# A change to a kernel

A Trainium2 kernel in raw Bass. Each change is traced through the code before it is run; then its result is given, and at the end why.

## The inputs

From the reference program:

~~~python
kernel_name = 'mk_audio_tower_d1_tok_aud1d512_r4_067c72'
~~~

The reference program's inputs, by name, type and shape:

~~~text
x: float32 [32, 40000]
L0_ffn_Wq: float32 [512, 128]
L0_ffn_bq: float32 [512]
L0_ffn_ln_g: float32 [64]
L0_ffn_ln_b: float32 [64]
L0_ffn_keys0: float32 [64, 32]
L0_ffn_keys1: float32 [64, 32]
L0_ffn_expert_down: float32 [4096, 128]
L0_ffn_expert_up: float32 [4096, 128]
~~~

## The kernel

This version passes the check below. Parts that the changes do not touch are left out, as marked.

~~~python
from contextlib import ExitStack
import numpy as np
import concourse.bass as bass
from concourse import mybir
F32 = mybir.dt.float32
BF16 = mybir.dt.bfloat16
I32 = mybir.dt.int32
U32 = mybir.dt.uint32
ALU = mybir.AluOpType
ACT = mybir.ActivationFunctionType
AX = mybir.AxisListType
D = 128
B, LEN = 32, 40000
NF = LEN // D + 1
TAIL = LEN - (NF - 1) * D
PAIRS = B // 2
PT = 2 * NF
NT = 5
START = [0, 128, 256, 384, PT - 128]
NTILES = PAIRS * NT
CH = [(0, 128), (128, 128), (256, NF - 256)]
H, QD, HALF, KEYS, TOP = 8, 64, 32, 64, 16
CAND = [(0, 1, 16, 0), (1, 1, 8, 16), (2, 2, 5, 24), (4, 4, 3, 34), (8, 8, 1, 46)]
NC = 54
NC8 = 38
FOLD = [(slice(34, 38), 0, 12), (slice(38, 42), 0, 8), (slice(42, 46), 0, 4), (slice(50, 54), 0, 4),
        (slice(46, 50), 1, 4), (slice(32, 34), 1, 12)]
NX, NY = 32, 4
NS = 4
NG, NQ = 4, 32
PICKED = -1000.0
SHIFT = 64.0
BASE = 768.0
RSQRT_MAGIC = float(0x5F3759DF)
RING = [0, 1, 0, 1, 2]
F_USES = [
# ... lines 37 to 39 left out
READ = {"VAR": ("stat_full", 1, 1), "ST0": ("stdT_full", 2, 1), "ST1": ("stdT_full", 2, 2)}
for _b in range(2):
    READ[f"xT{_b}"] = ("xT_copied", 2, _b + 1)
    READ[f"hc{_b}"] = ("hcs_full", 2, _b + 1)
    READ[f"xnT{_b}"] = ("xnT_copied", 2, _b + 1)
    READ[f"O{_b}"] = ("h2c_full", 2, _b + 1)
    READ[f"VT{_b}"] = ("vt_full", 2, _b + 1)
    READ[f"hT{_b}"] = ("hidTn_full", 2, _b + 1)
    for _c in range(3):
# ... lines 49 to 51 left out
def ring_use(k, t):
    return 2 * k + t // 2 if t < NT - 1 else k
def after(eng, sem, value):
    if isinstance(value, int) and value <= 0:
        return
    eng.wait_ge(sem, value)
def exists(k, t, lag):
    return not isinstance(k, int) or 0 <= NT * k + t - lag < NTILES
def build(nc, x, Wq, bq, ln_g, ln_b, keys0, keys1, down, up, ident_d, dct_d, indc_d, sel_d, row8_d, sel3_d, out):
    h2_dram = nc.dram_tensor("h2_scratch", [B * NF, D], F32).ap()
    out_rows = out.rearrange("b f d -> (b f) d")
    ctx = ExitStack()
    with ctx:
        def sb(name, shape, dt=F32):
            return ctx.enter_context(nc.sbuf_tensor(name, shape, dt))
        def pb(name, shape):
            return ctx.enter_context(nc.psum_tensor(name, shape, F32))
        def sem(name):
            return ctx.enter_context(nc.semaphore(name))
# ... lines 71 to 74 left out
        indc = sb("indc", [128, 5, 40])
        cneg64 = sb("cneg64", [128, 1])
        cpick = sb("cpick", [128, 1])
        cquart = sb("cquart", [128, 1])
        cdig = sb("cdig", [128, NS])
        c15 = sb("c15", [128, 86])
        WcT = sb("WcT", [128, 512])
        WK = sb("WK", [128, 1024])
        bKs = sb("bKs", [81, 1024], BF16)
        WB = indc[:, 4, 24:40]
# ... lines 85 to 97 left out
        KB = sb("KB", [128, 256])
        DT = sb("DT", [128, 128])
# ... lines 100 to 102 left out
        hcs = sb("hcs", [128, 2, 3, D + 1])
        xns = sb("xns", [128, 2, 3, D + 1])
        xnT = xT
        E = sb("E", [128, 2, 3, NF])
        h2c = sb("h2c", [128, 2, 3, D])
        h2n = sb("h2n", [128, 2, 3, D])
        hid = sb("hid", [128, 2, 3, D])
        hidTn = sb("hidTn", [128, PT])
        hidT = sb("hidT", [128, NT, 128])
        sq = sb("sq", [128, 4, PT])
        statT = sb("statT", [40, PT])
        rden = sb("rden", [128, 6])
        ss = [sb(f"ss{i}", [128, 6]) for i in (1, 2)]
        root_x, root_xh, root_y, root_a = (sb(f"root_{w}", [128, 86]) for w in ("x", "xh", "y", "a"))
        sv = [root_x[:, 80:86], sb("sv2", [128, 6])]
        sxh = [root_xh[:, 80:86], sb("sxh2", [128, 6])]
        sy = [root_y[:, 80:86], sb("sy2", [128, 6])]
        n2, rn = root_x[:, 0:80], root_y[:, 0:80]
        sa = sb("sa", [128, 40])
        v3 = sb("v3", [128, 40])
        xh3 = sb("xh3", [128, 40])
        y3 = sb("y3", [128, 40])
# ... lines 125 to 157 left out
        alpha = sb("alpha", [128, 3, 2, 128, NQ], BF16)
        WD = sb("WD", [128, 3, 3 * NY, NQ])
        ws = sb("ws", [128, NY, NQ])
        GL = sb("GL", [128, NY, NT, NQ])
        G = sb("G", [128, NY, NQ])
# ... lines 163 to 189 left out
        SC = pb("SC", [128, 1024])
        U = pb("U", [128, 512])
        EB = pb("EB", [128, 512])
        STE = EB[:, 0:256]
        QB = [pb(f"QB{i}", [128, 512]) for i in range(2)]
        FO = QB[1][:, 384:512]
        FB = [pb(f"FB{i}", [128, 512]) for i in range(2)]
        names = """loaded head_loaded xin_zeroed zeroed wqT_full bmean_full wmean_full wcT_full bqc_in_full gbq_full bm_half bqT_full kss_part
            kseed_full knewton kn_full kbT_full dT_full weights_ready x_full xT_copied ss1_full sv1 seed1_full
            newton1 xn_full xnT_copied e_full rden_full h2c_full ss2_full sv2 seed2_full newton2 h2_full
            hid_full hidTn_full sq_full v3_full seed3_full newton3 std_full stdT_full hidT_full
            inner_full gelu_full gl_full hcs_full scores_full sraw_full eb_full
            halves_full vs_full cs_full idxf_full ci_full c2_full zexp_full m_full wexp_full zs_full
# ... lines 203 to 211 left out
        def f_use(name):
            bank = 0 if name in F_USES[0] else 1
            return bank, F_USES[bank].index(name)
        def f_claim(eng, name, j):
            b, i = f_use(name)
            what, per, at = READ[F_USES[b][i - 1]]
            after(eng, s[what], per * (j if i else j - 1) + at)
            return FB[b]
        def f_wait(eng, name, j):
            b, i = f_use(name)
            eng.wait_ge(f_full[b], len(F_USES[b]) * j + i + 1)
            return FB[b]
# ... lines 224 to 233 left out
            def pair(k, fronts):
                for t in range(NT):
                    for p in range(4):
                        slot(k, t, p)
                        if fronts > 0:
                            front(k + 1, t, p)
                        if fronts > 1 and t == NT - 1 and p >= 2:
                            front(k + 2, -1, p)
# ... lines 242 to 277 left out
            def front(j, t, p):
                if (t, p) == (2, 0):
                    if not isinstance(j, int) or j + 1 < PAIRS:
                        load_x(j + 1)
                if (t, p) in ((2, 1), (2, 2)):
                    b = p - 1
                    row = (2 * j + b) * NF
                    sp.wait_ge(s["h2_full"], 2 * j + b + 1)
                    sp.dma_start(h2_dram[bass.ds(row, 256), :].rearrange("(c p) d -> p c d", c=2),
                                 h2n[:, b, 0:2, :]).then_inc(h2_stored[b], 16)
                    sp.dma_start(h2_dram[bass.ds(row + 256, NF - 256), :],
                                 h2n[0:NF - 256, b, 2, :]).then_inc(h2_stored[b], 16)
# ... lines 290 to 316 left out
            def transposes(name, j, src, rows_done):
                b = int(name[-1])
                bank = f_claim(pe, name, j)
                rows_done()
                for c, (st, n) in enumerate(CH):
                    last = nc.tensor.transpose(bank[:, st:st + n], src[0:n, b, c, 0:D], ident[0:n, 0:n])
                last.then_inc(f_full[f_use(name)[0]], 1)
# ... lines 324 to 392 left out
            def inner(k):
                pe.wait_ge(s["sraw_full"], NT * k + NT)
                for y in range(NY):
                    at = 160 * y if y < 3 else 512
                    for g in range(NG):
                        w = DT[:, y:128:NY]
                        last = mm(SC[32 * g:32 * g + 32, at:at + 160], w, hidT[:, :, NQ * g:NQ * g + NQ], start=True, stop=True)
                last.then_inc(s["inner_full"], 1)
            def scores(k1, t1):
                pe.wait_ge(s["hidT_full"], k1 + 1)
                pe.wait_ge(s["stdT_full"], 2 * k1 + 2)
                after(pe, s["sraw_full"], NT * k1 + t1)
                after(pe, s["gelu_full"], k1)
                for half in range(2):
                    cols = slice(512 * half, 512 * half + 512)
                    mm(SC[:, cols], hidT[:, t1, :], WK[:, cols], start=True, stop=False)
                    last = mm(SC[:, cols], stdT[:, t1, :], bKs[:, cols], start=False, stop=True)
                last.then_inc(s["scores_full"], 1)
            def rows(src, eye, dst, end):
                for a in range(2):
                    last = mm(dst[:, 128 * a:128 * a + 128], src[:, 16 * a:16 * a + 16, :].rearrange("p c h -> p (c h)"),
                              eye[:], start=(a == 0), stop=False, skip_group_check=True)
                for i, (cells, a, row) in enumerate(FOLD):
                    w = H * (cells.stop - cells.start)
                    last = mm(dst[8 * row:8 * row + w, 128 * a:128 * a + 128],
                              src[:, cells, :].rearrange("p c h -> p (c h)"), eye[:], start=False,
                              stop=(end and i == len(FOLD) - 1), skip_group_check=True)
                return last
            def less(buf, i):
                return mm(U[:, 0:256], minusb[:], wp[:, buf, i, :], start=False, stop=(i == 1), skip_group_check=True)
# ... lines 423 to 505 left out
        def _(act):
            A = nc.scalar.activation
            def setup():
                act.wait_ge(s["kbT_full"], 1)
                A(KB[:], SC[:, 0:256], ACT.Copy).then_inc(s["weights_ready"], 1)
                act.wait_ge(s["dT_full"], 1)
                A(DT[:], QB[0][:, 0:128], ACT.Copy).then_inc(s["weights_ready"], 1)
                act.wait_ge(s["bqT_full"], 1)
                A(bqc[:], QB[1][:, 0:4], ACT.Copy).then_inc(s["weights_ready"], 1)
                A(identb[:], ident[:], ACT.Copy).then_inc(s["identb_full"], 1)
                A(minusb[:], ident[:], ACT.Copy, scale=-1.0).then_inc(s["identb_full"], 1)
                act.wait_ge(s["weights_ready"], 5)
                act.wait_ge(s["zeroed"], 2)
                A(sel3b[:].rearrange("p j n -> p (j n)"), sel3[:], ACT.Copy).then_inc(s["identb_full"], 1)
            def squares(dst, src, over, b, done):
                for c, (st, n) in enumerate(CH):
                    last = A(over[0:n, b, c, 0:D], src(c, n), ACT.Square, accum_out=dst[0:n, 3 * b + c:3 * b + c + 1])
                last.then_inc(done, 1)
                return last
            def front(j, t, p):
                if (t, p) == (-1, 3):
                    if j == 0:
                        act.wait_ge(s["zeroed"], 2)
                    for b in range(2):
                        bank = f_wait(act, f"xT{b}", j)
                        A(xT[:, NF * b:NF * b + NF], bank[:, 0:NF], ACT.Copy).then_inc(s["xT_copied"], 1)
                if (t, p) == (0, 0):
                    for b in range(2):
                        bank = f_wait(act, f"hc{b}", j)
                        squares(ss[0], lambda c, n: bank[0:n, 129 * c:129 * c + D], xns, b, s["ss1_full"])
                        after(act, s["h2c_full"], 2 * j + b - 1)
                        A(hcs[:, b, 0:2, :], bank[:, 0:258].rearrange("p (c d) -> p c d", c=2), ACT.Copy)
                        n = CH[2][1]
                        A(hcs[0:n, b, 2, :], bank[0:n, 258:387], ACT.Copy).then_inc(s["hcs_full"], 1)
                if (t, p) == (0, 2):
                    act.wait_ge(s["newton1"], 12 * j + 12)
                    act.wait_ge(s["hcs_full"], 2 * j + 2)
                    for b in range(2):
                        for c, (st, n) in enumerate(CH):
                            last = A(xns[0:n, b, c, 0:D], hcs[0:n, b, c, 0:D], ACT.Copy,
                                     scale=sy[0][0:n, 3 * b + c:3 * b + c + 1])
                        last.then_inc(s["xn_full"], 1)
                if (t, p) == (0, 3):
                    for b in range(2):
                        bank = f_wait(act, f"xnT{b}", j)
                        A(xnT[:, NF * b:NF * b + NF], bank[:, 0:NF], ACT.Copy).then_inc(s["xnT_copied"], 1)
                if (t, p) in ((0, 3), (1, 0)):
                    b = t
                    after(act, s["gl_full"], j - 1)
                    for c, (st, n) in enumerate(CH):
                        name = f"S{b}{c}"
                        bank = f_wait(act, name, j)
                        A(E[0:n, b, c, :], bank[0:n, 0:NF], ACT.Exp, bias=cneg64[0:n, :]).then_inc(s["e_full"], 1)
                if (t, p) == (2, 0):
                    for b in range(2):
                        act.wait_ge(s["h2c_full"], 2 * j + b + 1)
                        squares(ss[1], lambda c, n: h2c[0:n, b, c, :], hid, b, s["ss2_full"])
                    for b in range(2):
                        after(act, h2_stored[b], 32 * j)
                        for c, (st, n) in enumerate(CH):
                            last = A(h2n[0:n, b, c, :], h2c[0:n, b, c, :], ACT.Identity, bias=hcs[0:n, b, c, D:D + 1])
                        last.then_inc(s["h2_full"], 1)
                if (t, p) == (2, 1):
                    act.wait_ge(s["newton2"], 12 * j + 12)
                    for b in range(2):
                        for c, (st, n) in enumerate(CH):
# ... lines 572 to 574 left out
                if (t, p) == (2, 2):
                    for b in range(2):
                        bank = f_wait(act, f"hT{b}", j)
                        A(hidTn[:, NF * b:NF * b + NF], bank[:, 0:NF], ACT.Copy).then_inc(s["hidTn_full"], 1)
                if (t, p) in ((2, 2), (3, 0)):
                    b = t - 2
                    for c in range(4):
                        bank = f_wait(act, f"P{b}{c}", j)
                        A(sq[:, c, NF * b:NF * b + NF], bank[:, 0:NF], ACT.Square, bias=bqc[:, c:c + 1]
                          ).then_inc(s["sq_full"], 1)
                if (t, p) in ((2, 3), (3, 1)):
                    b = t - 2
                    bank = f_wait(act, f"VT{b}", j)
                    after(act, s["stat_full"], j)
                    A(statT[:, NF * b:NF * b + NF], bank[0:40, 0:NF], ACT.Copy).then_inc(s["vt_full"], 1)
                if (t, p) == (4, 0):
                    act.wait_ge(s["hidTn_full"], 2 * j + 2)
                    A(hidT[:, 0:4, :].rearrange("p t c -> p (t c)"), hidTn[:, 0:512], ACT.Copy)
                    A(hidT[:, 4, :], hidTn[:, START[4]:PT], ACT.Copy).then_inc(s["hidT_full"], 1)
                if (t, p) == (4, 0):
                    bank = f_wait(act, "ST0", j)
                    A(stdT[:, 0:4, :], bank[0:81, :].rearrange("p (t c) -> p t c", t=4), ACT.Copy).then_inc(s["stdT_full"], 1)
                    bank = f_wait(act, "ST1", j)
                    A(stdT[:, 4, :], bank[0:81, 0:128], ACT.Copy).then_inc(s["stdT_full"], 1)
            def slot(k, t, p):
                n = NT * k + t
                if p == 0 and exists(k, t, 2):
# ... lines 602 to 605 left out
                    after(act, s["y_full"], n - 2)
                    A(m[:], c2[:], ACT.Relu, scale=-1.0, bias=cpick[:]).then_inc(s["m_full"], 1)
                    after(act, s["wz_full"], n - 2)
                    A(wexp[:], cs[:, buf, :, :], ACT.Exp).then_inc(s["wexp_full"], 1)
# ... lines 610 to 620 left out
                if p == 0 and exists(k, t, 1):
                    buf = RING[(t - 1) % NT]
                    act.wait_ge(s["halves_full"], n)
                    after(act, s["ci_full"], n - 1)
                    A(idxf[:], idx[:, buf, :, :], ACT.Identity, bias=cquart[:]).then_inc(s["idxf_full"], 1)
                if p == 0 and exists(k, t, 3):
                    act.wait_ge(s["eb_full"], n - 2)
# ... lines 628 to 635 left out
                if p == 3 and t == NT - 1 and exists(k, 0, 0):
                    act.wait_ge(s["gelu_full"], k + 1)
                    after(act, s["g_full"], NT * k)
                    A(GL[:].rearrange("p y t q -> p (y t q)"), GLn, ACT.Copy).then_inc(s["gl_full"], 1)
                if p == 1 and exists(k, t, -1):
                    buf = RING[(t + 1) % NT]
                    act.wait_ge(s["scores_full"], n + 2)
                    after(act, s["halves_full"], n)
                    A(sraw[:, buf, :], SC[:], ACT.Copy).then_inc(s["sraw_full"], 1)
                if p == 1 and exists(k, t, 3):
                    act.wait_ge(s["rest1_full"], n - 2)
                    A(wp[:, RING[(t - 3) % NT], 1, :], U[:, 0:256], ACT.Copy).then_inc(s["w2_full"], 1)
                if p == 2 and exists(k, t, 3):
                    act.wait_ge(s["rest2_full"], n - 2)
                    A(wp[:, RING[(t - 3) % NT], 2, :], U[:, 0:256], ACT.Copy).then_inc(s["w3_full"], 1)
                if exists(k, t, 4):
                    act.wait_ge(s["quads_full"], 4 * (n - 4) + p + 1)
                if p == 3 and exists(k, t, 5):
                    buf = RING[t]
                    act.wait_ge(s["fo_full"], n - 4)
                    act.wait_ge(out_stored[buf], 16 * ring_use(k - 1, t) + 16)
                    A(ofin[:, buf, :], FO, ACT.Copy).then_inc(s["fin_full"], 1)
                if exists(k, t, 4):
                    if p == 0:
# ... lines 660 to 680 left out
        def _(pool):
            tt = nc.gpsimd.tensor_tensor
            def newton(y, xh, a, c, sem_, base):
                i = 0
                for r in range(3):
                    for o, p0, p1, op in ((a, y, y, ALU.mult), (a, a, xh, ALU.mult), (a, a, c, ALU.add), (y, y, a, ALU.mult)):
                        if i:
                            pool.wait_ge(sem_, base + i)
                        tt(o, p0, p1, op).then_inc(sem_, 1)
                        i += 1
            def setup():
                nc.gpsimd.memset(xin[:], 0.0).then_inc(s["xin_zeroed"], 1)
                nc.gpsimd.memset(ss[0][:], 1.0)
                nc.gpsimd.memset(ss[1][:], 1.0)
                nc.gpsimd.memset(c15[:], 1.5)
                nc.gpsimd.memset(one[:], 1.0)
                nc.gpsimd.memset(kp[:], 0.0).then_inc(s["zeroed"], 1)
                nc.gpsimd.memset(xns[:], 1.0)
                nc.gpsimd.memset(stdin[:], 0.0)
                nc.gpsimd.memset(Gd[:], 0.0)
                nc.gpsimd.memset(cneg64[:], -SHIFT)
                nc.gpsimd.memset(cpick[:], PICKED + 1.0)
                for c in range(NS):
                    nc.gpsimd.memset(cdig[:, c:c + 1], BASE - float(NY * NX // NS * c))
                nc.gpsimd.memset(cquart[:], -0.75).then_inc(s["zeroed"], 1)
                pool.wait_ge(s["zeroed"], 2)
                nc.gpsimd.memset(stdin[:, :, 0, :, 8:9], 1.0)
            def late(t, p):
                if (t, p) == (0, 1):
                    pool.wait_ge(s["kseed_full"], 1)
                    newton(ky[:], kxh[:], ka[:], c15[0:64, 0:2], s["knewton"], 0)
            def front(j, t, p):
                if (t, p) == (0, 2) and j == 0:
                    pool.wait_ge(s["seed1_full"], 1)
                    newton(sy[0][:], sxh[0][:], sa[:, 0:6], c15[:, 0:6], s["newton1"], 0)
                if (t, p) == (2, 0):
                    pool.wait_ge(s["seed2_full"], j + 1)
                    newton(sy[1][:], sxh[1][:], sa[:, 0:6], c15[:, 0:6], s["newton2"], 12 * j)
                if (t, p) == (3, 3):
                    pool.wait_ge(s["seed3_full"], j + 1)
                    newton(y3[:], xh3[:], sa[:], c15[:, 0:40], s["newton3"], 12 * j)
                    pool.wait_ge(s["newton3"], 12 * j + 12)
                    tt(std[:], v3[:], y3[:], ALU.mult).then_inc(s["std_steps"], 1)
                    def parts(i):
                        return stdin[:, :, i, :, 0:H]
                    def thrice(a):
                        return a.rearrange("p (t h) -> p t h", t=NT).unsqueeze(2).to_broadcast([128, NT, 3, H])
                    by_tile = "p (t h) -> p t h"
                    pool.wait_ge(s["std_steps"], 5 * j + 1)
                    tt(parts(0), thrice(std[:]), thrice(one[:]), ALU.mult).then_inc(s["std_steps"], 1)
                    pool.wait_ge(s["std_steps"], 5 * j + 2)
                    tt(sdr[:].rearrange(by_tile, t=NT), std[:].rearrange(by_tile, t=NT), parts(0)[:, :, 0, :],
                       ALU.subtract).then_inc(s["std_steps"], 1)
                    pool.wait_ge(s["std_steps"], 5 * j + 3)
                    tt(parts(1), thrice(sdr[:]), thrice(one[:]), ALU.mult).then_inc(s["std_steps"], 1)
                    pool.wait_ge(s["std_steps"], 5 * j + 4)
                    tt(sdr[:].rearrange(by_tile, t=NT), sdr[:].rearrange(by_tile, t=NT), parts(1)[:, :, 0, :],
                       ALU.subtract).then_inc(s["std_steps"], 1)
                    pool.wait_ge(s["std_steps"], 5 * j + 5)
                    tt(parts(2), thrice(sdr[:]), thrice(one[:]), ALU.mult).then_inc(s["std_full"], 1)
            def half_norms(j):
                def halves(a):
                    return a.rearrange("p (n a) -> p n a", a=2)
                def both(a):
                    return a.unsqueeze(2).to_broadcast([128, 40, 2])
                tt(halves(nB[:]), halves(nB[:]), both(std[:]), ALU.mult).then_inc(s["nrm_steps"], 1)
                tt(halves(nC[:]), both(v3[:]), C2[:].unsqueeze(1).to_broadcast([128, 40, 2]), ALU.mult
                   ).then_inc(s["nrm_steps"], 1)
                pool.wait_ge(s["nrm_steps"], 4 * j + 2)
                tt(nw[:], nA[:], nC[:], ALU.add).then_inc(s["nrm_steps"], 1)
                pool.wait_ge(s["nrm_steps"], 4 * j + 3)
                tt(n2[:], nw[:], nB[:], ALU.add).then_inc(s["nrm_steps"], 1)
            def cells(dst, v, done):
                halves = v.rearrange("p (h a) r -> p h a r", a=2)
                for i0, ni, nj, off in CAND:
                    by = "p (j i) h -> p h i j" if i0 == 4 else "p (i j) h -> p h i j"
                    o = dst[:, off:off + ni * nj, :].rearrange(by, i=ni)
                    a0 = halves[:, :, 0, i0:i0 + ni].unsqueeze(3).to_broadcast([128, H, ni, nj])
                    a1 = halves[:, :, 1, 0:nj].unsqueeze(2).to_broadcast([128, H, ni, nj])
                    last = tt(o, a0, a1, ALU.add)
                last.then_inc(done, 1)
            def slot(k, t, p):
                n = NT * k + t
                if p == 0 and exists(k, t, 5):
                    pool.wait_ge(s["wd_full"], 4 * (n - 4))
                    wd = WD[:, RING[t], :, :]
                    tt(ws[:], wd[:, 0:NY, :], wd[:, NY:2 * NY, :], ALU.add).then_inc(s["ws_steps"], 1)
                    pool.wait_ge(s["ws_steps"], 2 * (n - 5) + 1)
                    tt(ws[:], ws[:], wd[:, 2 * NY:3 * NY, :], ALU.add).then_inc(s["ws_steps"], 1)
# ... lines 770 to 815 left out
        def _(dve):
            V = nc.vector
            def seed(x_, xh, y, done):
                V.tensor_scalar(xh, x_, -0.5, None, ALU.mult)
                V.tensor_scalar(y.bitcast(I32), x_.bitcast(I32), -0.5, RSQRT_MAGIC, ALU.mult, ALU.add).then_inc(done, 1)
            def heads(ap, n=QD):
                return ap.rearrange("p (h q) -> p h q", q=n)
            def setup():
                dve.wait_ge(s["loaded"], 16 * 17)
                dve.wait_ge(s["zeroed"], 1)
                V.tensor_tensor(ksq[:], kin[:], kin[:], ALU.mult).then_inc(s["kss_part"], 1)
                dve.wait_ge(s["kss_part"], 1)
                V.tensor_reduce(kss[:], ksq[:], AX.X, ALU.add).then_inc(s["kss_part"], 1)
                dve.wait_ge(s["kss_part"], 2)
                V.tensor_scalar(kss[:], kss[:], 1e-24, None, ALU.max).then_inc(s["kss_part"], 1)
                dve.wait_ge(s["kss_part"], 3)
                seed(kss[:], kxh[:], ky[:], s["kseed_full"])
                V.tensor_reduce(bmean[:], heads(bqB[:]), AX.X, ALU.add).then_inc(s["bmean_full"], 1)
                dve.wait_ge(s["bmean_full"], 1)
                V.tensor_scalar(bmean[:], bmean[:], 1.0 / QD, None, ALU.mult).then_inc(s["bmean_full"], 1)
                dve.wait_ge(s["bmean_full"], 2)
                V.tensor_tensor(heads(bqB[:]), heads(bqB[:]), bmean[:].unsqueeze(2).to_broadcast([128, H, QD]),
                                ALU.subtract).then_inc(s["bqc_in_full"], 1)
                dve.wait_ge(s["bqc_in_full"], 1)
                V.tensor_tensor(heads(gbq[:]), heads(bqB[:]), gB[:].unsqueeze(1).to_broadcast([128, H, QD]),
                                ALU.mult).then_inc(s["gbq_full"], 1)
                V.tensor_tensor(heads(bm1[:]), heads(sel[:]), bB[0:9, :].unsqueeze(1).to_broadcast([9, H, QD]),
                                ALU.mult)
                dve.wait_ge(s["gbq_full"], 1)
                V.tensor_tensor(Bm[:], row8[:], gbq[0:9, :], ALU.mult).then_inc(s["bm_half"], 1)
                dve.wait_ge(s["bm_half"], 1)
                V.tensor_tensor(Bm[:], Bm[:], bm1[:], ALU.add).then_inc(s["weights_ready"], 1)
                dve.wait_ge(s["wqT_full"], 1)
                V.tensor_reduce(wmean[:], heads(U[:]), AX.X, ALU.add).then_inc(s["wmean_full"], 1)
                dve.wait_ge(s["wmean_full"], 1)
                V.tensor_scalar(wmean[:], wmean[:], 1.0 / QD, None, ALU.mult).then_inc(s["wmean_full"], 1)
                dve.wait_ge(s["wmean_full"], 2)
                V.tensor_tensor(heads(WcT[:]), heads(U[:]), wmean[:].unsqueeze(2).to_broadcast([128, H, QD]),
                                ALU.subtract).then_inc(s["wcT_full"], 1)
                dve.wait_ge(s["wcT_full"], 1)
                V.tensor_tensor(heads(WgT[:]), heads(WcT[:]), gB[:].unsqueeze(1).to_broadcast([128, H, QD]),
                                ALU.mult).then_inc(s["weights_ready"], 1)
                dve.wait_ge(s["knewton"], 12)
                for i in range(4):
                    V.tensor_scalar(kp[:, i, 32 * i:32 * i + 32], kin[:, i % 2, :], ky[:, i % 2:i % 2 + 1], None,
                                    ALU.mult).then_inc(s["kn_full"], 1)
            def row_mean(i, j):
                dve.wait_ge((s["ss1_full"], s["ss2_full"])[i], 2 * j + 2)
                V.tensor_scalar(sv[i][:], ss[i][:], 1.0 / D, 1e-5, ALU.mult, ALU.add).then_inc((s["sv1"], s["sv2"])[i], 1)
            def row_seed(i, j, done):
                row_mean(i, j)
                dve.wait_ge((s["sv1"], s["sv2"])[i], j + 1)
                seed(sv[i][:], sxh[i][:], sy[i][:], done)
            def front(j, t, p):
                if (t, p) == (0, 1) and j == 0:
                    row_seed(0, j, s["seed1_full"])
                if (t, p) == (1, 3):
                    for b in range(2):
                        bank = f_wait(dve, f"O{b}", j)
                        dve.wait_ge(s["hcs_full"], 2 * j + b + 1)
                        V.reciprocal(rden[:, 3 * b:3 * b + 2], bank[:, 128:258:129])
                        n = CH[2][1]
                        V.reciprocal(rden[0:n, 3 * b + 2:3 * b + 3], bank[0:n, 386:387]).then_inc(s["rden_full"], 1)
                        dve.wait_ge(s["rden_full"], 2 * j + b + 1)
                        for c, (st, n) in enumerate(CH):
                            last = V.scalar_tensor_tensor(out=h2c[0:n, b, c, :], in0=bank[0:n, 129 * c:129 * c + D],
                                                          scalar=rden[0:n, 3 * b + c:3 * b + c + 1], in1=hcs[0:n, b, c, 0:D],
                                                          op0=ALU.mult, op1=ALU.add)
                        last.then_inc(s["h2c_full"], 1)
                if (t, p) == (2, 1):
                    row_seed(1, j, s["seed2_full"])
                if (t, p) == (3, 3):
                    bank = f_wait(dve, "VAR", j)
                    stat = bank[:, 0:40 * NT].rearrange("p (t n) -> p t n", t=NT)
                    V.tensor_scalar(v3[:].rearrange("p (t h) -> p t h", t=NT), stat[:, :, 0:H], 1e-5, None, ALU.add
                                    ).then_inc(s["v3_full"], 1)
                    V.tensor_copy(nA[:].rearrange("p (t n) -> p t n", t=NT), stat[:, :, 8:24])
                    V.tensor_tensor(nB[:].rearrange("p (t n) -> p t n", t=NT), stat[:, :, 24:40],
                                    Bc2[:].unsqueeze(1).to_broadcast([128, NT, 16]), ALU.add).then_inc(s["stat_full"], 1)
                    dve.wait_ge(s["v3_full"], j + 1)
                    seed(v3[:], xh3[:], y3[:], s["seed3_full"])
            def norms(j):
                dve.wait_ge(s["nrm_steps"], 4 * j + 4)
                dve.wait_ge(s["newton1"], 12 * j + 12)
                V.scalar_tensor_tensor(out=n2[:], in0=nw[:], scalar=1e-7, in1=n2[:], op0=ALU.mult, op1=ALU.max
                                       ).then_inc(s["n2_steps"], 1)
                dve.wait_ge(s["n2_steps"], 2 * j + 1)
                V.scalar_tensor_tensor(out=n2[:].rearrange("p (n a) -> p n a", a=2),
                                       in0=v3[:].unsqueeze(2).to_broadcast([128, 40, 2]), scalar=1e-24,
                                       in1=n2[:].rearrange("p (n a) -> p n a", a=2), op0=ALU.mult, op1=ALU.max
                                       ).then_inc(s["n2_steps"], 1)
                if j + 1 < PAIRS:
                    row_mean(0, j + 1)
                    dve.wait_ge(s["sv1"], j + 2)
                dve.wait_ge(s["n2_steps"], 2 * j + 2)
                after(dve, s["vs_full"], NT * j)
                after(dve, s["xn_full"], 2 * j + 2)
                seed(root_x[:], root_xh[:], root_y[:], s["seed4_full"])
            def digits(k, t):
                n = NT * k + t
                if exists(k, t, 3):
                    old = RING[(t - 3) % NT]
                    dve.wait_ge(s["his_full"], n - 2)
                    after(dve, s["beta_full"], n - 3)
                    V.scalar_tensor_tensor(out=lo[:], in0=STE, scalar=BASE, in1=hi[:, 0, :], op0=ALU.add, op1=ALU.subtract
                                           ).then_inc(s["lo_full"], 1)
                    after(dve, s["quads_full"], 4 * (n - 4))
                    h8 = hi[:].rearrange("p c (m q) -> p c m q", q=NQ)
                    a8 = alpha[:, old, :, :, :].rearrange("p a (g c x) q -> p c (a g) x q", g=NG, c=NS)
                    for xx in range(NX // NS):
                        last = V.tensor_scalar(a8[:, :, :, xx, :], h8, BASE + float(NY * xx), None, ALU.is_equal)
                    last.then_inc(s["alpha_full"], 1)
                    after(dve, s["bw_full"], n - 4)
                    dve.wait_ge(s["lo_full"], n - 2)
                    for y in range(NY):
                        last = V.tensor_scalar(beta[:, old, y, :], lo[:], y - 1.5, None, ALU.is_equal)
                    last.then_inc(s["beta_full"], 1)
            def slot(k, t, p):
# ... lines 934 to 938 left out
                if exists(k, t, 0) and p in (1, 2):
# ... lines 940 to 949 left out
                    else:
                        for i in range(16):
                            dve.wait_ge(chain, 16 + i + 1)
                            V.max(vals[:, buf, i, 8:16], rest[i]).then_inc(chain, 1)
                        for i in range(16):
                            V.max_index(idx[:, buf, i, 0:8], vals[:, buf, i, 0:8], raw[i]).then_inc(chain, 1)
                        if t == 0:
                            norms(k)
                        for i in range(16):
                            dve.wait_ge(chain, 32 + i + 1)
                            last = V.max_index(idx[:, buf, i, 8:16], vals[:, buf, i, 8:16], rest[i])
                            last.then_inc(chain if i < 15 else s["halves_full"], 1)
                if p == 2:
                    digits(k, t)
                if p == 1:
                    sums = exists(k, t, 2)
                    if sums:
                        dve.wait_ge(s["cand_chain"], 31)
                        dve.sem_clear(s["cand_chain"])
                        dve.wait_ge(s["zexp_full"], n - 1)
                        V.tensor_reduce(zs[:], zexp[:], AX.X, ALU.add).then_inc(s["zs_full"], 1)
                    if sums:
                        dve.wait_ge(s["zs_full"], n - 1)
                        after(dve, s["wz_full"], n - 2)
                        V.reciprocal(rz[:], zs[:]).then_inc(s["rz_full"], 1)
                if p == 3:
                    if exists(k, t, 1):
# ... lines 977 to 988 left out
                        for h in range(H):
                            dve.wait_ge(chain, 2 * H + h + 1)
                            V.match_replace(c2[:, :, h], top[:, h, 8:16], crest[:, h, :], PICKED
                                            ).then_inc(chain if h < H - 1 else s["c2_full"], 1)
                    if exists(k, t, 0):
                        dve.wait_ge(s["top_chain"], 79)
                        dve.sem_clear(s["top_chain"])
            def late(t, p):
                if (t, p) == (0, 1):
                    setup()
                if (t, p) == (2, 1):
                    step = s["wb_steps"]
                    V.tensor_tensor(heads(tmpb[:]), heads(WgT[:]), bB[:].unsqueeze(1).to_broadcast([128, H, QD]), ALU.mult
                                    ).then_inc(step, 1)
                    dve.wait_ge(step, 1)
                    V.tensor_reduce(WB, heads(tmpb[:], HALF), AX.X, ALU.add).then_inc(step, 1)
                    dve.wait_ge(step, 2)
                    V.tensor_scalar(WB, WB, 2.0, None, ALU.mult).then_inc(step, 1)
                    V.tensor_tensor(heads(tmpb[:]), heads(gbq[:]), bB[:].unsqueeze(1).to_broadcast([128, H, QD]), ALU.mult
                                    ).then_inc(step, 1)
                    dve.wait_ge(step, 4)
                    V.tensor_reduce(Bc2[:], heads(tmpb[:], HALF), AX.X, ALU.add).then_inc(step, 1)
                    dve.wait_ge(step, 5)
                    V.tensor_scalar(Bc2[:], Bc2[:], 2.0, None, ALU.mult)
                    V.tensor_tensor(bsq[:], bB[:], bB[:], ALU.mult).then_inc(step, 1)
                    dve.wait_ge(step, 6)
                    V.tensor_reduce(C2[:], heads(bsq[:], HALF), AX.X, ALU.add).then_inc(step, 1)
                    V.tensor_tensor(gsq[:], gcol[:], gcol[:], ALU.mult).then_inc(step, 1)
                    dve.wait_ge(step, 8)
# ... lines 1018 to 1034 left out
    tt = np.arange(D)[None, :].astype(np.float64)
    basis = np.cos(np.pi * (2.0 * tt + 1.0) * kk / (2.0 * D))
    scale = np.full((D, 1), np.sqrt(2.0 / D))
    scale[0, 0] = np.sqrt(1.0 / D)
# ... lines 1039 to 1057 left out
_INS = ["x", "L0_ffn_Wq", "L0_ffn_bq", "L0_ffn_ln_g", "L0_ffn_ln_b", "L0_ffn_keys0", "L0_ffn_keys1",
        "L0_ffn_expert_down", "L0_ffn_expert_up"]
def kernel(**inputs):
# ... lines 1061 to 1064 left out
    for name, a in [(n, inputs[n]) for n in _INS] + list(constants().items()):
        a = np.ascontiguousarray(a)
        arrays[f"in_{name}"] = a
        args.append(nc.dram_tensor(f"in_{name}", a.shape, mybir.dt.from_np(a.dtype), kind="ExternalInput").ap())
    out = nc.dram_tensor("out_0", (B, NF, D), F32, kind="ExternalOutput").ap()
# ... lines 1070 to 1073 left out
~~~

## The check

Each version is built for the chip and then run in the instruction-level simulator with its race detector on. The run must end, and the outputs must be finite and agree with the reference within bounds. A version can fail by a data race, a semaphore race, a deadlock, NaN or inf, wrong values, a read of memory that it has not written, or a refusal by the build. The simulator fills memory that was never written with NaN and refuses most reads of bytes that still belong to an earlier tile.

## Change 1, to the kernel above

~~~diff
--- before.py
+++ after.py
@@ -42,7 +42,7 @@
     READ[f"xT{_b}"] = ("xT_copied", 2, _b + 1)
     READ[f"hc{_b}"] = ("hcs_full", 2, _b + 1)
     READ[f"xnT{_b}"] = ("xnT_copied", 2, _b + 1)
-    READ[f"O{_b}"] = ("h2c_full", 2, _b + 1)
+    READ[f"O{_b}"] = ("osc_full", 2, _b + 1)
     READ[f"VT{_b}"] = ("vt_full", 2, _b + 1)
     READ[f"hT{_b}"] = ("hidTn_full", 2, _b + 1)
     for _c in range(3):
@@ -75,6 +75,7 @@
         indc = sb("indc", [128, 5, 40])
         cneg64 = sb("cneg64", [128, 1])
         cpick = sb("cpick", [128, 1])
+        cseed = sb("cseed", [128, 2])
         cquart = sb("cquart", [128, 1])
         cdig = sb("cdig", [128, NS])
         c15 = sb("c15", [128, 86])
@@ -105,6 +106,7 @@
         xnT = xT
         E = sb("E", [128, 2, 3, NF])
         h2c = sb("h2c", [128, 2, 3, D])
+        osc = sb("osc", [128, 2, 3, D])
         h2n = sb("h2n", [128, 2, 3, D])
         hid = sb("hid", [128, 2, 3, D])
         hidTn = sb("hidTn", [128, PT])
@@ -196,7 +198,7 @@
         FB = [pb(f"FB{i}", [128, 512]) for i in range(2)]
         names = """loaded head_loaded xin_zeroed zeroed wqT_full bmean_full wmean_full wcT_full bqc_in_full gbq_full bm_half bqT_full kss_part
             kseed_full knewton kn_full kbT_full dT_full weights_ready x_full xT_copied ss1_full sv1 seed1_full
-            newton1 xn_full xnT_copied e_full rden_full h2c_full ss2_full sv2 seed2_full newton2 h2_full
+            newton1 xn_full xnT_copied e_full rden_full osc_full h2c_full ss2_full sv2 seed2_full newton2 h2_full
             hid_full hidTn_full sq_full v3_full seed3_full newton3 std_full stdT_full hidT_full
             inner_full gelu_full gl_full hcs_full scores_full sraw_full eb_full
             halves_full vs_full cs_full idxf_full ci_full c2_full zexp_full m_full wexp_full zs_full
@@ -517,6 +519,12 @@
                 act.wait_ge(s["weights_ready"], 5)
                 act.wait_ge(s["zeroed"], 2)
                 A(sel3b[:].rearrange("p j n -> p (j n)"), sel3[:], ACT.Copy).then_inc(s["identb_full"], 1)
+            def guess(x_, xh, y, done):
+                A(xh, x_, ACT.Copy, scale=-0.5)
+                A(y.bitcast(I32), x_.bitcast(I32), ACT.Identity, scale=-0.5, bias=cseed[0:x_.shape[0], 0:1]).then_inc(done, 1)
+            def row_mean(i, j):
+                act.wait_ge(s["ss1_full"] if i == 0 else s["ss2_full"], 2 * j + 2)
+                A(sv[i][:], ss[i][:], ACT.Identity, scale=1.0 / D, bias=cseed[:, 1:2]).then_inc(s["sv1"] if i == 0 else s["sv2"], 1)
             def squares(dst, src, over, b, done):
                 for c, (st, n) in enumerate(CH):
                     last = A(over[0:n, b, c, 0:D], src(c, n), ACT.Square, accum_out=dst[0:n, 3 * b + c:3 * b + c + 1])
@@ -533,6 +541,13 @@
                     for b in range(2):
                         bank = f_wait(act, f"hc{b}", j)
                         squares(ss[0], lambda c, n: bank[0:n, 129 * c:129 * c + D], xns, b, s["ss1_full"])
+                    after(act, s["newton1"], 12 * j)
+                    row_mean(0, j)
+                    if isinstance(j, int) and j == 0:
+                        act.wait_ge(s["sv1"], 1)
+                        guess(sv[0][:], sxh[0][:], sy[0][:], s["seed1_full"])
+                    for b in range(2):
+                        bank = f_wait(act, f"hc{b}", j)
                         after(act, s["h2c_full"], 2 * j + b - 1)
                         A(hcs[:, b, 0:2, :], bank[:, 0:258].rearrange("p (c d) -> p c d", c=2), ACT.Copy)
                         n = CH[2][1]
@@ -556,10 +571,22 @@
                         name = f"S{b}{c}"
                         bank = f_wait(act, name, j)
                         A(E[0:n, b, c, :], bank[0:n, 0:NF], ACT.Exp, bias=cneg64[0:n, :]).then_inc(s["e_full"], 1)
+                if (t, p) == (1, 3):
+                    for b in range(2):
+                        bank = f_wait(act, f"O{b}", j)
+                        act.wait_ge(s["rden_full"], 2 * j + b + 1)
+                        after(act, s["h2_full"], 2 * j + b - 1)
+                        for c, (st, n) in enumerate(CH):
+                            last = A(osc[0:n, b, c, :], bank[0:n, 129 * c:129 * c + D], ACT.Copy,
+                                     scale=rden[0:n, 3 * b + c:3 * b + c + 1])
+                        last.then_inc(s["osc_full"], 1)
                 if (t, p) == (2, 0):
                     for b in range(2):
                         act.wait_ge(s["h2c_full"], 2 * j + b + 1)
                         squares(ss[1], lambda c, n: h2c[0:n, b, c, :], hid, b, s["ss2_full"])
+                    row_mean(1, j)
+                    act.wait_ge(s["sv2"], j + 1)
+                    guess(sv[1][:], sxh[1][:], sy[1][:], s["seed2_full"])
                     for b in range(2):
                         after(act, h2_stored[b], 32 * j)
                         for c, (st, n) in enumerate(CH):
@@ -587,6 +614,9 @@
                     bank = f_wait(act, f"VT{b}", j)
                     after(act, s["stat_full"], j)
                     A(statT[:, NF * b:NF * b + NF], bank[0:40, 0:NF], ACT.Copy).then_inc(s["vt_full"], 1)
+                if (t, p) == (3, 3):
+                    act.wait_ge(s["v3_full"], j + 1)
+                    guess(v3[:], xh3[:], y3[:], s["seed3_full"])
                 if (t, p) == (4, 0):
                     act.wait_ge(s["hidTn_full"], 2 * j + 2)
                     A(hidT[:, 0:4, :].rearrange("p t c -> p (t c)"), hidTn[:, 0:512], ACT.Copy)
@@ -645,6 +675,12 @@
                 if p == 1 and exists(k, t, 3):
                     act.wait_ge(s["rest1_full"], n - 2)
                     A(wp[:, RING[(t - 3) % NT], 1, :], U[:, 0:256], ACT.Copy).then_inc(s["w2_full"], 1)
+                if p == 2 and t == 0 and exists(k, 0, 0):
+                    if k + 1 < PAIRS:
+                        act.wait_ge(s["sv1"], k + 2)
+                    act.wait_ge(s["n2_steps"], 2 * k + 2)
+                    after(act, s["vs_full"], NT * k)
+                    guess(root_x[:], root_xh[:], root_y[:], s["seed4_full"])
                 if p == 2 and exists(k, t, 3):
                     act.wait_ge(s["rest2_full"], n - 2)
                     A(wp[:, RING[(t - 3) % NT], 2, :], U[:, 0:256], ACT.Copy).then_inc(s["w3_full"], 1)
@@ -700,6 +736,9 @@
                 nc.gpsimd.memset(Gd[:], 0.0)
                 nc.gpsimd.memset(cneg64[:], -SHIFT)
                 nc.gpsimd.memset(cpick[:], PICKED + 1.0)
+                nc.gpsimd.memset(cseed[:, 0:1], RSQRT_MAGIC)
+                nc.gpsimd.memset(cseed[:, 1:2], 1e-5)
+                nc.gpsimd.memset(root_x[:], 1.0)
                 for c in range(NS):
                     nc.gpsimd.memset(cdig[:, c:c + 1], BASE - float(NY * NX // NS * c))
                 nc.gpsimd.memset(cquart[:], -0.75).then_inc(s["zeroed"], 1)
@@ -713,6 +752,13 @@
                 if (t, p) == (0, 2) and j == 0:
                     pool.wait_ge(s["seed1_full"], 1)
                     newton(sy[0][:], sxh[0][:], sa[:, 0:6], c15[:, 0:6], s["newton1"], 0)
+                if (t, p) == (1, 3):
+                    for b in range(2):
+                        pool.wait_ge(s["osc_full"], 2 * j + b + 1)
+                        pool.wait_ge(s["hcs_full"], 2 * j + b + 1)
+                        tt(h2c[:, b, 0:2, :], osc[:, b, 0:2, :], hcs[:, b, 0:2, 0:D], ALU.add)
+                        n = CH[2][1]
+                        tt(h2c[0:n, b, 2, :], osc[0:n, b, 2, :], hcs[0:n, b, 2, 0:D], ALU.add).then_inc(s["h2c_full"], 1)
                 if (t, p) == (2, 0):
                     pool.wait_ge(s["seed2_full"], j + 1)
                     newton(sy[1][:], sxh[1][:], sa[:, 0:6], c15[:, 0:6], s["newton2"], 12 * j)
@@ -743,6 +789,7 @@
                     return a.rearrange("p (n a) -> p n a", a=2)
                 def both(a):
                     return a.unsqueeze(2).to_broadcast([128, 40, 2])
+                pool.wait_ge(s["stat_full"], j + 1)
                 tt(halves(nB[:]), halves(nB[:]), both(std[:]), ALU.mult).then_inc(s["nrm_steps"], 1)
                 tt(halves(nC[:]), both(v3[:]), C2[:].unsqueeze(1).to_broadcast([128, 40, 2]), ALU.mult
                    ).then_inc(s["nrm_steps"], 1)
@@ -859,31 +906,14 @@
                 for i in range(4):
                     V.tensor_scalar(kp[:, i, 32 * i:32 * i + 32], kin[:, i % 2, :], ky[:, i % 2:i % 2 + 1], None,
                                     ALU.mult).then_inc(s["kn_full"], 1)
-            def row_mean(i, j):
-                dve.wait_ge((s["ss1_full"], s["ss2_full"])[i], 2 * j + 2)
-                V.tensor_scalar(sv[i][:], ss[i][:], 1.0 / D, 1e-5, ALU.mult, ALU.add).then_inc((s["sv1"], s["sv2"])[i], 1)
-            def row_seed(i, j, done):
-                row_mean(i, j)
-                dve.wait_ge((s["sv1"], s["sv2"])[i], j + 1)
-                seed(sv[i][:], sxh[i][:], sy[i][:], done)
             def front(j, t, p):
-                if (t, p) == (0, 1) and j == 0:
-                    row_seed(0, j, s["seed1_full"])
                 if (t, p) == (1, 3):
                     for b in range(2):
                         bank = f_wait(dve, f"O{b}", j)
-                        dve.wait_ge(s["hcs_full"], 2 * j + b + 1)
+                        after(dve, s["h2c_full"], 2 * j + b - 1)
                         V.reciprocal(rden[:, 3 * b:3 * b + 2], bank[:, 128:258:129])
                         n = CH[2][1]
                         V.reciprocal(rden[0:n, 3 * b + 2:3 * b + 3], bank[0:n, 386:387]).then_inc(s["rden_full"], 1)
-                        dve.wait_ge(s["rden_full"], 2 * j + b + 1)
-                        for c, (st, n) in enumerate(CH):
-                            last = V.scalar_tensor_tensor(out=h2c[0:n, b, c, :], in0=bank[0:n, 129 * c:129 * c + D],
-                                                          scalar=rden[0:n, 3 * b + c:3 * b + c + 1], in1=hcs[0:n, b, c, 0:D],
-                                                          op0=ALU.mult, op1=ALU.add)
-                        last.then_inc(s["h2c_full"], 1)
-                if (t, p) == (2, 1):
-                    row_seed(1, j, s["seed2_full"])
                 if (t, p) == (3, 3):
                     bank = f_wait(dve, "VAR", j)
                     stat = bank[:, 0:40 * NT].rearrange("p (t n) -> p t n", t=NT)
@@ -892,8 +922,6 @@
                     V.tensor_copy(nA[:].rearrange("p (t n) -> p t n", t=NT), stat[:, :, 8:24])
                     V.tensor_tensor(nB[:].rearrange("p (t n) -> p t n", t=NT), stat[:, :, 24:40],
                                     Bc2[:].unsqueeze(1).to_broadcast([128, NT, 16]), ALU.add).then_inc(s["stat_full"], 1)
-                    dve.wait_ge(s["v3_full"], j + 1)
-                    seed(v3[:], xh3[:], y3[:], s["seed3_full"])
             def norms(j):
                 dve.wait_ge(s["nrm_steps"], 4 * j + 4)
                 dve.wait_ge(s["newton1"], 12 * j + 12)
@@ -904,13 +932,6 @@
                                        in0=v3[:].unsqueeze(2).to_broadcast([128, 40, 2]), scalar=1e-24,
                                        in1=n2[:].rearrange("p (n a) -> p n a", a=2), op0=ALU.mult, op1=ALU.max
                                        ).then_inc(s["n2_steps"], 1)
-                if j + 1 < PAIRS:
-                    row_mean(0, j + 1)
-                    dve.wait_ge(s["sv1"], j + 2)
-                dve.wait_ge(s["n2_steps"], 2 * j + 2)
-                after(dve, s["vs_full"], NT * j)
-                after(dve, s["xn_full"], 2 * j + 2)
-                seed(root_x[:], root_xh[:], root_y[:], s["seed4_full"])
             def digits(k, t):
                 n = NT * k + t
                 if exists(k, t, 3):
@@ -953,9 +974,9 @@
                             V.max(vals[:, buf, i, 8:16], rest[i]).then_inc(chain, 1)
                         for i in range(16):
                             V.max_index(idx[:, buf, i, 0:8], vals[:, buf, i, 0:8], raw[i]).then_inc(chain, 1)
-                        if t == 0:
-                            norms(k)
                         for i in range(16):
+                            if t == 0 and i == 8:
+                                norms(k)
                             dve.wait_ge(chain, 32 + i + 1)
                             last = V.max_index(idx[:, buf, i, 8:16], vals[:, buf, i, 8:16], rest[i])
                             last.then_inc(chain if i < 15 else s["halves_full"], 1)
@@ -998,6 +1019,7 @@
                     setup()
                 if (t, p) == (2, 1):
                     step = s["wb_steps"]
+                    dve.wait_ge(s["weights_ready"], 5)
                     V.tensor_tensor(heads(tmpb[:]), heads(WgT[:]), bB[:].unsqueeze(1).to_broadcast([128, H, QD]), ALU.mult
                                     ).then_inc(step, 1)
                     dve.wait_ge(step, 1)
~~~

### Trace

1. The hunks, in order.
- `READ["O{b}"]`: the O bank is now released by `osc_full`, not `h2c_full`.
- New SBUF `cseed` [128,2], new `osc` [128,2,3,D], new semaphore `osc_full`.
- ACT gains `guess` (writes `xh`, `y`) and `row_mean` (reads `ss[i]`, writes `sv[i]`).
- ACT front (0,0): loop split; `newton1` wait, `row_mean(0,j)`, `guess` for j = 0.
- ACT front (1,3): O bank times `rden` into `osc`.
- ACT front (2,0): `row_mean(1,j)`, `guess` on `sv[1]`, `seed2_full`.
- ACT front (3,3): `guess` on `v3`, `seed3_full`.
- ACT slot (0,2): `guess(root_x, root_xh, root_y)`, `seed4_full`.
- Pool setup: memsets of `cseed`, `root_x`. Pool front (1,3): `h2c = osc + hcs`. `half_norms`: `stat_full` wait.
- DVE: `row_mean`, `row_seed`, the `h2c` ops and three seeds removed; new `h2c_full` wait; `norms` moved to i == 8; `weights_ready` wait in `late`.

2. Order of stages. `pair` runs `slot(k,t,p)` then `front(k+1,t,p)`. The driver, `F_USES` and parts of `slot` are left out.

3. `cseed`: written before its first read? The memsets precede the second `zeroed` increment, which sits on the `cquart` memset. ACT waits `zeroed >= 2` in front (-1,3) for j == 0, ahead of (0,0). The Trainium skill, GPSIMD Engine Reference, says each Q7 core takes its own partitions in order and an instruction completes only when all eight cores are done. The `cquart` completion therefore covers `cseed` and `root_x`.

4. Legality. `osc` copy: PSUM input, SBUF pointer scale, fp32, on ACT. Pool's add reads only SBUF tiles `osc` and `hcs`. `guess` uses an int32 view on input and output of an Identity activation with an fp32 pointer bias; the Trainium skill does not say whether the build takes it. This stays open as a small risk. `osc` adds 2·3·128·4 = 3072 bytes per partition; the total cannot be formed.

5. O bank: two engines at once? b = 0, j = 0: DVE `f_wait`, two reciprocals, `rden_full` = 1. ACT waits `rden_full >= 1`, reads the bank, `osc_full` = 1. PE reclaims at `osc_full >= 2*j + b + 1`. For b = 1, the O1 matmuls either need `osc_full >= 1` or go to the other bank. DVE finishes with a bank before ACT starts on it.

6. `rden` and `osc` reuse. DVE at j = 1, b = 0 waits `h2c_full >= 1`; Pool raised that after `osc_full >= 1`, which follows ACT's reads of `rden[:, 0:3]`. At j = 15, b = 1: `h2c_full >= 30`, pair 14's b = 1. ACT overwrites `osc` after `h2_full >= 2j+b-1`, which ACT raised after waiting `h2c_full` at (2,0) of pair j-1. Both chains hold. Chunk 2 uses n = 313 − 256 = 57 rows on both the write and the read.

7. `h2c` overwrite by Pool. Readers in the printed lines are ACT's squares and `h2n` ops of pair j-1. Pool waits `osc_full`, raised after ACT's wait on `h2_full >= 2j+b-1`, whose increment sits on the last `h2n` op for b. `hcs` rewrite is still held by `h2c_full >= 2j+b-1`, now Pool's. Ordered.

8. `sv[0]` is `root_x[:, 80:86]`. Old code: DVE wrote it inside `norms(j)` for pair j+1, and DVE seeded from `root_x[:]`. New code: ACT writes it in front(j) at (0,0), that is at pair j-1, (0,0). Counts: `ss1_full` reaches 2j+2 after both squares; `sv1` reaches j+1. The previous reader is ACT's root `guess` at slot(j-2, 0, 2), which reads all of `root_x`. The wait `newton1 >= 12j`: j = 1 needs 12, from Pool's front(0) (0,2); j = 2 needs 24. Front (0,2) waits `newton1 >= 12j+12`, so the count to 24 comes from a Pool Newton run on the root tiles in lines left out, presumably behind `seed4_full`. On that reading the overwrite follows the read.

9. Root `guess` at slot(k,0,2): what does it read and write? It reads `root_x[:, 0:86]` and writes `root_xh[:]` and `root_y[:]`, including `sy[0] = root_y[:, 80:86]` and `sxh[0]`. k = 0: `sv1 >= 2` (front(1) (0,0), earlier on ACT), `n2_steps >= 2`, `vs_full` wait skipped. k = 7: `sv1 >= 9`, `n2_steps >= 16`, `vs_full >= 35`. k = 15: no `sv1` wait, `n2_steps >= 32`. These three waits match the removed ones.

10. The removed block had a fourth wait: `after(dve, s["xn_full"], 2 * j + 2)`. It has no counterpart in the new ACT block. It guarded the overwrite of `sy[0]` against ACT's `xns` copies in front(k) (0,2), which read `scale=sy[0][...]`. Reader and writer are now both on ACT. Is there a chain from `xn_full` = 2k+2 to the write? PE's `transposes` for `xnT{b}` reads `xns` and calls `rows_done`, whose body is left out; ACT then runs `f_wait(act, "xnT{b}", j)` at (0,3) of front(k), a full pair before slot(k,0,2). The transposes cannot be correct in the passing code without following those copies, so ACT has observed their completion through the `f_full` wait. The hazard closes on that wait.

11. `root_x` against DVE. `norms(k)` writes columns 0:80, ACT's `row_mean` writes 80:86: disjoint. Pool's `half_norms(k+1)` rewrites `n2` after `std`, behind `seed3_full` from ACT front(k+1) (3,3), which follows front (0,2)'s wait `newton1 >= 12(k+1)+12`, the root Newton run. Ordered on the reading of step 8.

12. `guess` on `v3`. DVE raises `v3_full` = j+1; ACT waits, seeds, Pool waits `seed3_full`. The old seed came after the `nA`/`nB` writes on DVE; that cover is gone, and `pool.wait_ge(s["stat_full"], j + 1)` replaces it. DVE's next write of `v3` follows the VAR bank, behind `vt_full` from ACT. ACT reaches that after front(j+1) (0,2), whose `newton1` wait trails `norms(j)` and `nrm_steps >= 4j+4`. `xh3`, `y3` rewrites follow the same chain.

13. `sv[1]`, `sy[1]`, `ss[1]`. `row_mean(1,j)` waits `ss2_full >= 2j+2`, then `sv2 >= j+1` before `guess`. The prior Newton run was observed at (2,1) by `newton2 >= 12(j-1)+12`. The `sy[1]` readers raise `hid_full`, and ACT saw the hT bank at (2,2). `ss[0]` rewrite at j+1 follows `sv1 >= k+2`.

14. Deadlock? ACT slot(k,0,2) waits `n2_steps`; `norms(k)` needs `nrm_steps` 4k+4, from Pool's `half_norms(k)`, and `newton1` 12k+12. ACT front(k+1) (0,2) follows the slot's `guess` and waits on Pool's root run. At (1,3), DVE → ACT → Pool runs within one stage. `weights_ready >= 5` is the full count of three ACT and two printed DVE increments. No cycle appears in the printed lines.

15. Weighing. No fault is certain. The riskiest access is the root `guess` overwriting `sy[0]` without the `xn_full` wait, closed by `f_wait(act, f"xnT{b}", j)` at (0,3). Remaining risks are the int32 activation, SBUF space and unprinted Pool stages. The version should pass.

Verdict before the run: it passes the check (chance of passing: 66 in 100).

### Result

The version passed the check. It also gave the right result on a Trainium2 chip.

## Why change 1 passed

A near version failed with a data race:

~~~text
RaceCondition: Single-core race (core 0)
READ(alpha) without proper synchronization with prior op WRITE(alpha) which is DVE instruction #16, but this READ is only synchronized with DVE instructions through #15.
Prior Instruction I-23355 : DVE TensorTensor wait:S[wcT_full]>=1 out=[dt.float32@alpha_set+6976:[[12288, 128], [1, 512]]] in=[dt.float32@WcT_set:[[512, 128], [1, 512]], dt.float32@alpha_set+8000:[[12288, 128], [0, 8], [1, 64]]] op=AluOpType.mult  update:S[weights_ready]++1
[cut]
~~~

From that version to this one:

~~~diff
--- before.py
+++ after.py
@@ -1020,4 +1020,5 @@
                 if (t, p) == (2, 1):
                     step = s["wb_steps"]
+                    dve.wait_ge(s["weights_ready"], 5)
                     V.tensor_tensor(heads(tmpb[:]), heads(WgT[:]), bB[:].unsqueeze(1).to_broadcast([128, H, QD]), ALU.mult
                                     ).then_inc(step, 1)
~~~

The break that the near version showed was in DVE's `late` at (2,1), whose first op reads `WgT[:]`. DVE's `setup` writes `WgT` with `V.tensor_tensor(heads(WgT[:]), heads(WcT[:]), gB..., ALU.mult).then_inc(s["weights_ready"], 1)`. The message's prior instruction matches that line: a wait on `wcT_full>=1`, input `WcT`, a multiply and an update of `weights_ready`. That line is also the sixteenth op of DVE's `setup`, which agrees with #16. The message names the buffer `alpha` as its output, so `WgT` is a view into it.

The rule stands in the message: the read was synchronized with DVE instructions through #15, and the write is #16. The Trainium skill, VectorE: DVE Perf Modes, says the per-op drain does not make a same-engine read-after-write safe. It also says one intervening op removes the stale read, and the `kp` ops intervene, so harm on a chip is not shown (not run).

`dve.wait_ge(s["weights_ready"], 5)` closes the gap. The printed increments are three on ACT and two on DVE, so 5 includes the `WgT` write. The cut message does not name the reader, but the one line that differs stands on DVE directly before the `tmpb` multiply, which reads `WgT`.

The earlier kernel had no such wait. There, DVE waited on its own later ops: `dve.wait_ge(s["rden_full"], 2 * j + b + 1)` at (1,3) and the `sv2` wait in `row_seed(1, j, ...)` at (2,1). The change removes both from DVE. They likely gave the cover, because the message counts how far along DVE's own instructions the read is synchronized. The driver that fixes this order is left out.

The trace in hindsight. The trace reached the pass without examining the deciding hazard. Step 14 treated `weights_ready >= 5` only as a deadlock question; its count of three plus two is right. Step 15 ranked the `sy[0]` overwrite as the riskiest access, while the fault a run showed was the `WgT` read. Step 10 closed the dropped `xn_full` wait through `rows_done`, which is left out. Steps 8, 11, 12 and 13 rested on an unprinted root Newton run and on unprinted `hid_full` lines; step 5 left the O bank assignment open. The result settles the int32 `guess` activation, SBUF space, deadlock and the dropped `xn_full` wait, and the chip run gave right values.

To carry over. When work and its waits move off an engine, list the later reads on that engine that those waits may have ordered, including reads of its own earlier writes. Treat a newly added wait as a possible sign of such a read, and find the earlier access it covers.
